# A change to a kernel

A Trainium2 kernel in raw Bass. Each change is traced through the code before it is run; then its result is given, and at the end why.

## The inputs

From the reference program:

~~~python
kernel_name = 'mk_early_fusion_embed_d2_tok_img768_r4_f64e65'
~~~

The reference program's inputs, by name, type and shape:

~~~text
x: float32 [8, 2, 128, 128]
x_txt: int32 [8, 128]
mask_BS_i2_0: int32 [8, 128]
L0_tok_proj_w: float32 [192, 512]
L0_tok_proj_b: float32 [192]
L0_tok_pos_emb: float32 [1, 64, 192]
L0_txt_token_table: float32 [8000, 192]
L0_txt_segm_table: float32 [3, 192]
L0_attn_W_biv: float32 [192, 192]
L0_attn_b_biv: float32 [192]
L0_attn_W_decay: float32 [1, 192]
L0_attn_b_decay: float32 [1]
L0_attn_W_in: float32 [192, 192]
L0_attn_b_in: float32 [192]
L0_ffn_router_w: float32 [192, 8]
L0_ffn_router_b: float32 [8]
L0_ffn_w1: float32 [8, 192, 288]
L0_ffn_b1: float32 [8, 288]
L0_ffn_w2: float32 [8, 288, 192]
L0_ffn_b2: float32 [8, 192]
L1_attn_qkv_w: float32 [576, 192]
L1_attn_proj_w: float32 [192, 192]
L1_attn_proj_b: float32 [192]
L1_ffn_ln_gamma: float32 [192]
L1_ffn_ln_beta: float32 [192]
L1_ffn_router_w: float32 [192, 8]
L1_ffn_w1: float32 [8, 192, 768]
L1_ffn_w2: float32 [8, 768, 192]
~~~

## The kernel

This version passes the check below. Parts that the changes do not touch are left out, as marked.

~~~python
from contextlib import ExitStack
import numpy as np
import concourse.bass as bass
from concourse import mybir
F32 = mybir.dt.float32
BF16 = mybir.dt.bfloat16
I32 = mybir.dt.int32
U32 = mybir.dt.uint32
ALU = mybir.AluOpType
ACT = mybir.ActivationFunctionType
AX = mybir.AxisListType.X
P = 128
B, NPATCH, NTXT, D = 8, 64, 128, 192
T = NPATCH + NTXT
NTOK = B * T
NJ = NTOK // P
NPJ = B * NPATCH // P
KC = 96
NK = D // KC
PD = 512
VOCAB, NSEG = 8000, 3
NB = D // 3
NCH = 4
NE = 8
TOPK = 2
NA = TOPK * NJ
NT = NTOK * TOPK // P + NE - 1
HID0, HID1 = 288, 768
HC0, HC1 = 96, 128
NH, HD = 12, 16
ROWS = NTOK + P
EPS = 1e-5
TCH = 64
NCHUNK = T // TCH
RING = 4
NV = 5
TWO_PI = 2.0 * np.pi
C1 = 6.28125
C2 = TWO_PI - C1
MAGIC = 1.5 * 2.0 ** 23
PI_DOWN = 3.1415925
C_ID, C_TRI, C_ONE, C_IOTA, C_MASK = 0, P, 2 * P, 3 * P, 4 * P
KV = KC + KC // HD
C_THR = C_MASK + KV
C_RST = C_THR + NJ
C_TOK = C_RST + NE * NJ
C_PAD = C_TOK + 2 * NJ
C_EPS, C_HPI, C_PART, C_MAGIC = C_PAD + 1, C_PAD + 2, C_PAD + 3, C_PAD + 4
NCONST = C_MAGIC + 2
def build(nc, x, out):
    ctx = ExitStack()
    with ctx:
        def sb(name, shape, dt=F32):
            return ctx.enter_context(nc.sbuf_tensor(name, shape, dt))
        def sem(name):
            return ctx.enter_context(nc.semaphore(name))
        class Chain:
            def __init__(self, eng, s):
                self.eng, self.sem, self.n = eng, s, 0
            def __call__(self, ins):
                self.n += 1
                ins.then_inc(self.sem, 1)
                self.eng.wait_ge(self.sem, self.n)
        xd = nc.dram_tensor("xn_rows", [ROWS, D], F32, kind="Internal").ap()
        acc = [nc.dram_tensor(f"acc{p}", [ROWS, D], F32, kind="Internal").ap() for p in range(2)]
        sums_of = [acc, [out, out]]
        DIST = [2, 1]
# ... lines 68 to 73 left out
        xn = sb("xn", [P, NJ, D])
        a1 = sb("a1", [P, NJ, D])
# ... lines 76 to 119 left out
        def carve(reg, n):
            nonlocal o
            o += n
            return reg[:, o - n:o]
# ... lines 124 to 127 left out
        U = NCH * TCH
        def unit(n):
            v = carve(reg1, n * U)
            return v.rearrange("p (c a t) -> p c a t", c=n, a=NCH)
# ... lines 132 to 153 left out
        o = 0
        qT = carve(reg2, NK * NTOK)[0:KC, :].rearrange("p (g t) -> p g t", g=NK)
        kb = carve(reg2, NJ * D).rearrange("p (j n) -> p j n", j=NJ)
        vb = carve(reg2, NJ * NK * KV).rearrange("p (j n) -> p j n", n=KV)
        kvm = carve(reg2, 2 * 4 * KV)[0:KC, :].rearrange("p (i a n) -> p i a n", i=2, a=4)
        assert o <= NR2
        reg3 = sb("reg3", [P, NA * P])
        oneA = reg3[:, 0:NA * P // 2].bitcast(BF16).rearrange("p (a r) -> p a r", a=NA)
        oneT = reg3[:, NA * P // 2:NA * (P + 32) // 2].bitcast(BF16).rearrange("p (a q) -> p a q", a=NA)
        oneB = a1[:, :, :].rearrange("p j n -> p (j n)")[:, 0:NA * NV * 16].bitcast(BF16).rearrange(
            "p (a v q) -> p a v q", a=NA, v=NV)
        attT = reg3[0:KC + 1, 0:NK * NTOK].rearrange("p (g t) -> p g t", g=NK)
        att = a1
        o = 0
        hact = carve(reg3, HID1)
# ... lines 169 to 172 left out
        bank = [ctx.enter_context(nc.psum_tensor(f"bank{i}", [P, 512], F32)) for i in range(8)]
# ... lines 174 to 190 left out
        sq_ready = sem("sq_ready"); th2_ready = sem("th2_ready"); th_ready = sem("th_ready")
        rk_ready = sem("rk_ready"); turns_ready = sem("turns_ready"); seg_ev = sem("seg_ev"); hist_ready = sem("hist_ready"); y_ready = sem("y_ready"); trig_ready = sem("trig_ready")
        m_ready = sem("m_ready")
        scanned = sem("scanned"); back_mm = sem("back_mm")
        xd_written = sem("xd_written")
        lg_mm = sem("lg_mm"); ex_in = sem("ex_in"); ex_out = sem("ex_out"); msk_ready = sem("msk_ready")
        rank_mm = sem("rank_mm"); one_ready = sem("one_ready"); oneB_ready = sem("oneB_ready"); gate_ready = sem("gate_ready")
        slot_ready = sem("slot_ready"); oneP_ready = sem("oneP_ready"); gpart_ready = sem("gpart_ready"); inv_mm = sem("inv_mm")
        route_done = sem("route_done")
        gidx_ready = sem("gidx_ready"); sidx_ready = sem("sidx_ready")
        xs_ready = [sem(f"xs_ready{s}") for s in range(RING)]
        scat = [sem(f"scat{s}") for s in range(RING)]
        tx_mm = sem("tx_mm"); tx_ev = sem("tx_ev"); g1_mm = sem("g1_mm"); act_done = sem("act_done")
        w1r_act = sem("w1r_act"); w1r_dve = sem("w1r_dve")
        th_mm = sem("th_mm"); th_ev = sem("th_ev"); g2_mm = sem("g2_mm"); y_ev = sem("y_ev")
        acc_ld = [sem(f"acc_ld{g}") for g in range(2)]
        kv_mm = sem("kv_mm"); k_ev = sem("k_ev"); v_ev = sem("v_ev"); q_mm = sem("q_mm"); q_ev = sem("q_ev")
        bb_ready = sem("bb_ready"); bias_mm = sem("bias_mm"); rwg_ready = sem("rwg_ready")
        st_mm = sem("st_mm"); st_ev = sem("st_ev"); nd_mm = sem("nd_mm"); att_ready = sem("att_ready")
        at_mm = sem("at_mm"); at_ev = sem("at_ev")
        res_done = sem("res_done"); xt5_mm = sem("xt5_mm"); xT5_ready = sem("xT5_ready")
        pr_mm = sem("pr_mm"); stored = sem("stored")
        block = ctx.enter_context(nc.Block())
        NPAIR = NJ // 2
        NBP = B // 2
        LG_BANK = [6, 7, 5, 4]
        NAP = 8
        RECIP_AT = [3 * TCH // 8, TCH // 8, 0]
        XT_PASS = {1: 0, 2: 1, 3: 2}
        def trio(i):
            return [i, NPJ + 2 * i, NPJ + 2 * i + 1]
        GROUPS = {n: [list(range(4 * g, 4 * g + 4)) for g in range(3)] for n in (1, 2, 3)}
        GROUPS[4] = GROUPS[5] = [trio(i) for i in range(NBP)]
        def ln_sem(n, g):
            return (0, 3 * (n - 1) + g + 1) if n < 5 else (1, g + 1)
        def ln_cols(n, g):
            m = len(GROUPS[n][0])
            return slice(m * g, m * g + m)
        def tok_rows(dram, buf):
            dv = dram[0:NTOK, :].rearrange("(b t) n -> b t n", b=B)
            pairs = [(dv[a::2, 0:NPATCH, :].rearrange("b t n -> t b n"), buf[NPATCH * a:NPATCH * (a + 1), 0:NPJ, :])
                     for a in range(2)]
            pairs.append((dv[:, NPATCH:T, :].rearrange("b t n -> t b n"), buf[:, NPJ:NJ, :]))
            return pairs
        def prep_angle(eng, ns, link, c):
            tt, ts = ns.tensor_tensor, ns.tensor_scalar
            eng.wait_ge(sq_ready, c + 1)
            link(tt(th[:, 0], sq[:, 0], sq[:, 1], ALU.add))
            tt(th[:, 0], th[:, 0], sq[:, 2], ALU.add).then_inc(th2_ready, 1)
            eng.wait_ge(th_ready, c + 1)
            if c == 0:
                link(ts(yy[:, 0], th[:, 1], float(1.0 / TWO_PI), MAGIC, ALU.mult, ALU.add))
                ts(nn[:, 0], yy[:, 0], MAGIC, -C1, ALU.subtract, ALU.mult)
                link(ts(nn[:, 1], yy[:, 0], MAGIC, -C2, ALU.subtract, ALU.mult))
            else:
                eng.wait_ge(turns_ready, c)
            link(tt(nn[:, 0], nn[:, 0], th[:, 1], ALU.add))
            link(tt(yy[:, 0], nn[:, 0], nn[:, 1], ALU.add))
            ts(yy[:, 0], yy[:, 0], -PI_DOWN, PI_DOWN, ALU.max, ALU.min).then_inc(y_ready, 1)
        def prep_matrix(eng, ns, link, c):
            tt = ns.tensor_tensor
            t0 = c * TCH
            b3 = [P, 3, NCH, TCH]
            bb = biv[:, :, :, t0:t0 + TCH]
            eng.wait_ge(trig_ready, c + 1)
            d = dec[:, :, t0:t0 + TCH]
            tt(dd[:, 0], trig[:, 0], d, ALU.mult)
            link(tt(dd[:, 1], trig[:, 2], d, ALU.mult))
            eng.wait_ge(rk_ready, c + 1)
            tt(dd[:, 0], dd[:, 0], rk[:, 0], ALU.mult)
            link(tt(dd[:, 2], d, dd[:, 1], ALU.subtract))
# ... lines 262 to 268 left out
            def ent(r, cc):
                return Mt[:, t0:t0 + TCH, :, r, cc].rearrange("p t a -> p a t")
# ... lines 271 to 277 left out
            link(last)
            eng.sem_inc(m_ready, 1)
        def squares_of(act, c):
            t0 = c * TCH
            if c == 0:
                act.wait_ge(ev_dve, 3)
            else:
                act.wait_ge(ev_act, 12)
                act.wait_ge(m_ready, c)
            nc.scalar.activation(sq, biv[:, :, :, t0:t0 + TCH], ACT.Square).then_inc(sq_ready, 1)
        def theta_of(act, link, c):
            act.wait_ge(th2_ready, c + 1)
            ins = nc.scalar.activation(th[:, 1], th[:, 0], ACT.Sqrt)
            ins.then_inc(th_ready, 1)
            if c:
                act.wait_ge(th_ready, c + 1)
                link(nc.scalar.activation(yy[:, 0], th[:, 1], ACT.Identity, bias=con[:, C_MAGIC:C_MAGIC + 1],
                                          scale=float(1.0 / TWO_PI)))
                link(nc.scalar.activation(yy[:, 0], yy[:, 0], ACT.Identity, bias=con[:, C_MAGIC + 1:C_MAGIC + 2]))
                nc.scalar.activation(nn[:, 0], yy[:, 0], ACT.Copy, scale=-C1)
                nc.scalar.activation(nn[:, 1], yy[:, 0], ACT.Copy, scale=-C2).then_inc(turns_ready, 1)
        def trig_of(act, link, c):
            act.wait_ge(y_ready, c + 1)
            nc.scalar.activation(trig[:, 0], yy[:, 0], ACT.Sin)
            link(nc.scalar.activation(trig[:, 1], yy[:, 0], ACT.Abs))
            nc.scalar.activation(trig[:, 2], trig[:, 1], ACT.Sin, bias=con[:, C_HPI:C_HPI + 1],
                                 scale=-1.0).then_inc(trig_ready, 1)
        def recip_of(dve, V, link, c):
            dve.wait_ge(th_ready, c + 1)
            link(V.tensor_scalar(rk[:, 0], th[:, 1], 1e-8, None, ALU.max))
            V.reciprocal(rk[:, 0], rk[:, 0]).then_inc(rk_ready, 1)
        @block.sync
        def _(sp):
            sp.dma_start(projT, x["projT"].rearrange("(k p) n -> p k n", p=P)).then_inc(ld_patch, 16)
            sp.dma_start(patchT, x["patchT"].rearrange("(k p) t -> p k t", p=P)).then_inc(ld_patch, 16)
            sp.dma_start(con[:, :], x["consts"]).then_inc(ld_con, 16)
            for k in range(NK):
                sp.dma_start(wst[0:KC, k, :, :], x["wst"][k * KC:(k + 1) * KC, :, :]).then_inc(ld_wst, 16)
            sp.dma_start(wst[KC:KC + 1, 1, :, :], x["wst_b"]).then_inc(ld_wst, 16)
            sp.wait_ge(xn_ready, NJ)
            sp.wait_ge(zero_ready, 1)
            for p in range(2):
                sp.dma_start(acc[p].rearrange("(a p) n -> p a n", p=P),
                             zero.unsqueeze(1).to_broadcast([P, ROWS // P, D])).then_inc(zero_done, 16)
            sp.dma_start(xd[NTOK:ROWS, :], zero).then_inc(zero_done, 16)
            sp.dma_start(out[NTOK:ROWS, :], zero).then_inc(zero_done, 16)
            for e in range(NE):
                sp.dma_start(w1a[0:KC, e, :, :], x["w1a"][e].rearrange("(k p) f -> p k f", p=KC)).then_inc(ld_ffn0, 16)
                sp.dma_start(w2a[0:KC, e, :, :], x["w2a"][e].rearrange("(c p) n -> p c n", p=KC)).then_inc(ld_ffn0, 16)
            sp.dma_start(w1a[KC:KC + 1, :, 1, :], x["b1a"].rearrange("(a e) f -> a e f", a=1)).then_inc(ld_ffn0, 16)
            sp.dma_start(w2a[KC:KC + 1, :, 2, :], x["b2a"].rearrange("(a e) n -> a e n", a=1)).then_inc(ld_ffn0, 16)
            def write_rows(n):
                for dst, src in tok_rows(xd, xn):
                    sp.dma_start(dst, src).then_inc(xd_written, 16)
            def wait_scatters(l):
                for s in range(RING):
                    sp.wait_ge(scat[s], 16 * (sum(1 for i in range(NT) if i % RING == s) * (l + 1)))
            sp.wait_ge(xn_ready, 2 * NJ)
            write_rows(0)
            wait_scatters(0)
            for p, buf in enumerate((xn, a1)):
                for dr, sbuf in tok_rows(acc[p], buf):
                    sp.dma_start(sbuf, dr).then_inc(acc_ld[p], 16)
            for e in range(NE):
                sp.dma_start(w1b[:, e, :, :], x["w1b"][e].rearrange("(k p) f -> p k f", p=KC)).then_inc(ld_ffn1, 16)
                sp.dma_start(w2b[:, e, :, :], x["w2b"][e].rearrange("(c p) n -> p c n", p=HC1)).then_inc(ld_ffn1, 16)
            sp.wait_ge(xn5_ready, NJ)
            write_rows(1)
            sp.wait_ge(res_done, NBP)
            for dr, sbuf in tok_rows(out, h):
                sp.dma_start(dr, sbuf).then_inc(stored, 16)
            sp.wait_ge(stored, 16 * 3)
            wait_scatters(1)
        @block.gpsimd
        def _(pool):
            link = Chain(pool, pool_self)
            nc.gpsimd.memset(zero, 0.0).then_inc(zero_ready, 1)
            nc.gpsimd.memset(prod, 0.0)
            link(nc.gpsimd.memset(hist, 1.0))
            nc.gpsimd.memset(hist[:, 0, :, 0:3], 0.0).then_inc(hist_ready, 1)
            pool.wait_ge(ids_ready, 1)
            for b in range(B):
                pool.indirect_dma_start(xn[:, NPJ + b, :], None, x["table"],
                                        bass.IndirectOffsetOnAxis(ap=ids2[:, b:b + 1], axis=0)
                                        ).then_inc(gath[b // 2], 16)
            for c in range(1, NCHUNK):
                prep_angle(pool, nc.gpsimd, link, c)
                prep_matrix(pool, nc.gpsimd, link, c)
            def route_share(l):
                G = nc.gpsimd
                pool.wait_ge(gate_ready, l + 1)
                link(G.tensor_copy(valb[:, 2], gate[:, :, :]))
                link(G.tensor_tensor(gres[:, 0], gate[:, :, :], valb[:, 2], ALU.subtract))
                link(G.tensor_copy(valb[:, 3], gres[:, 0]))
                link(G.tensor_tensor(gres[:, 1], gres[:, 0], valb[:, 3], ALU.subtract))
                G.tensor_copy(valb[:, 4], gres[:, 1]).then_inc(gpart_ready, 1)
                pool.wait_ge(slot_ready, l + 1)
                for a in range(NAP):
                    G.tensor_scalar(oneA[:, a, :], iotab[:, :], slf[:, 2, a:a + 1], None,
                                    ALU.is_equal).then_inc(oneP_ready, 1)
            def expert_dma(l):
                base = {s: l * sum(1 for i in range(NT) if i % RING == s) for s in range(RING)}
                def gather(iv, s):
                    pool.wait_ge(gidx_ready, l * NT + iv * RING + s + 1)
                    pool.sem_inc(pool_turn, 1)
                    pool.indirect_dma_start(xs[:, s, :], None, xd,
                                            bass.IndirectOffsetOnAxis(ap=gidx[:, s:s + 1], axis=0)
                                            ).then_inc(xs_ready[s], 16)
                def scatter(iv, s):
                    i = iv * RING + s
                    pool.wait_ge(sidx_ready, l * NT + i + 1)
                    pool.wait_ge(y_ev, l * NT + i + 1)
                    s2 = (s - DIST[l]) % RING
                    n = base[s2] + iv + (1 if s >= DIST[l] else 0)
                    if not (isinstance(n, int) and n == 0):
                        pool.wait_ge(scat[s2], 16 * n)
                    pool.sem_inc(pool_turn, 1)
                    pool.indirect_dma_start(sums_of[l][s % 2],
                                            bass.IndirectOffsetOnAxis(ap=sidx[:, s:s + 1], axis=0),
                                            ys[:, s, :], None, compute_op=ALU.add).then_inc(scat[s], 16)
                pool.wait_ge(xd_written, 16 * 3 * (l + 1))
                pool.wait_ge(zero_done, 16 * 4)
                if l:
                    pool.wait_ge(stored, 16 * 3)
                for s in range(RING):
                    gather(0, s)
                for s in range(RING):
                    gather(1, s)
                    scatter(0, s)
                with pool.Fori(1, NT // RING - 1) as iv:
                    for s in range(RING):
                        gather(iv + 1, s)
                        scatter(iv, s)
                last = NT // RING - 1
                for s in range(RING):
                    if (last + 1) * RING + s < NT:
                        gather(last + 1, s)
                    scatter(last, s)
                for s in range(NT - (last + 1) * RING):
                    scatter(last + 1, s)
            for l in range(2):
                route_share(l)
                expert_dma(l)
        @block.scalar
        def _(act):
            link = Chain(act, act_self)
            act.dma_start(lab, x["labels"].partition_broadcast(NSEG)).then_inc(ld_lab, 16)
            act.dma_start(ids[:, :], x["ids"]).then_inc(ld_ids, 16)
            act.dma_start(segt[:, :], x["segm"]).then_inc(ld_seg, 16)
            act.dma_start(sinpos[:, :], x["sinpos"]).then_inc(ld_pos, 16)
            act.dma_start(bp[0:NPATCH, 0, :], x["pos"]).then_inc(ld_pos, 16)
            act.dma_start(bp[NPATCH:P, 0, :], x["pos"]).then_inc(ld_pos, 16)
            act.dma_start(bp[:, 1, :], x["projb"].partition_broadcast(P)).then_inc(ld_pos, 16)
            for k in range(NK):
                rows = slice(k * KC, (k + 1) * KC)
                act.dma_start(rw0[0:KC, k, :], x["rw0"][rows, :]).then_inc(ld_rt, 16)
                act.dma_start(rw1[0:KC, k, :], x["rw1"][rows, :]).then_inc(ld_rt, 16)
                act.dma_start(qkvw[:, k, :], x["qkvT"][rows, :]).then_inc(ld_attn, 16)
# ... lines 436 to 440 left out
            link(nc.scalar.activation(std[:, 0:1], con[:, C_EPS:C_EPS + 1], ACT.Sqrt))
            def ln_std(n, g):
                w, m = ln_sem(n, g)
                js = ln_cols(n, g)
                act.wait_ge(var_ready[w], m)
                nc.scalar.activation(std[:, js], mv[:, js, 1], ACT.Sqrt,
                                     bias=con[:, C_EPS:C_EPS + 1]).then_inc(std_ready[w], 1)
            def ln_norm(n, g, src):
                w, m = ln_sem(n, g)
                act.wait_ge(rstd_ready[w], m)
                done = xn_ready if n < 5 else xn5_ready
                for j, i in zip(GROUPS[n][g], range(NJ)[ln_cols(n, g)]):
                    nc.scalar.activation(xn[:, j, :], src[:, j, :], ACT.Identity,
                                         bias=nmr[:, i:i + 1], scale=rstd[:, i:i + 1]).then_inc(done, 1)
            def ln(n):
                for g in range(3):
                    ln_std(n, g)
                for g in range(3):
                    ln_norm(n, g, h)
            ln_std(1, 0)
            ln_norm(1, 0, h)
            ln_std(1, 1)
            ln_std(1, 2)
            ln_norm(1, 1, h)
            ln_norm(1, 2, h)
            def proj_evac(g, ccs=range(4)):
                for cc in ccs:
                    u = 4 * g + cc
                    act.wait_ge(proj_mm, u + 1)
                    ps = bank[2 + u % 6]
                    if g == 0:
                        halves = [(0, 0, 0, NPATCH), (1, 256, 0, NPATCH)]
                    else:
                        halves = [(g - 1, 0, NPATCH, T)]
                    for hf, col, t0, t1 in halves:
                        n = NCH * (t1 - t0)
                        pr = slice(64 * hf, 64 * hf + 64)
                        if cc == 3:
                            ins = nc.scalar.activation(
                                dec[pr, :, t0:t1], ps[pr, col:col + n].rearrange("p (a t) -> p a t", a=NCH),
                                ACT.Sigmoid)
                        else:
                            if g:
                                nc.scalar.activation(biv[pr, cc, :, t0:t1],
# ... lines 485 to 490 left out
            def xt_evac(q):
                act.wait_ge(xt_psum, q + 1)
                nc.scalar.activation(xT[0:KC, :, 256 * q:256 * q + 256],
                                     bank[q % 2][0:KC, :].rearrange("p (k t) -> p k t", k=NK),
                                     ACT.Copy).then_inc(xT_ready, 1)
# ... lines 496 to 508 left out
            def experts(l, func, hid):
                def copy_g(iv, s):
                    nc.scalar.activation(gidx[:, s:s + 1], idxs[:, bass.ds(iv * RING + s, 1)],
                                         ACT.Copy).then_inc(gidx_ready, 1)
                def copy_s(iv, s, first=False):
                    if not first:
                        act.wait_ge(scat[s], 16 * (per[s] * l + iv))
                    nc.scalar.activation(sidx[:, s:s + 1], idxs[:, bass.ds(iv * RING + s, 1)],
                                         ACT.Copy).then_inc(sidx_ready, 1)
                def nonlin(i, p):
                    act.wait_ge(g1_mm, l * NT + i + 1)
                    if hid == HID0:
                        nc.scalar.activation(hact[:, 0:hid], bank[2][:, 0:hid], func).then_inc(act_done, 1)
                    else:
                        half = hid // 2
                        nc.scalar.activation(hT2[:, p, 0:half], bank[2 + 2 * p][:, 0:half], func)
                        nc.scalar.activation(hT2[:, p, half:hid], bank[3 + 2 * p][:, 0:half],
                                             func).then_inc(act_done, 1)
                def copy_w(i, p):
                    e = act.value_load(et[0:1, bass.ds(i, 1)], min_val=0, max_val=NE - 1)
                    nc.scalar.activation(w1r[:, p, 1, :],
                                         w1b.rearrange("p e k f -> p (e k f)")[
                                             :, bass.ds(e * (NK * HID1) + HID1, HID1)],
                                         ACT.Copy).then_inc(w1r_act, 1)
                per = [sum(1 for i in range(NT) if i % RING == s) for s in range(RING)]
                act.wait_ge(route_done, l + 1)
                if l:
                    for s in range(RING):
                        act.wait_ge(scat[s], 16 * per[s])
                for s in range(RING):
                    copy_g(0, s)
                if l:
                    act.wait_ge(ld_ffn1, 16 * 2 * NE)
                    copy_w(0, 0)
                    copy_w(1, 1)
                nonlin(0, 0)
                def step(iv, s, first=False, g=True, more=True):
                    if g:
                        copy_g(iv + 1, s)
                    copy_s(iv, s, first=first)
                    if l and not (isinstance(iv, int) and iv * RING + s + 2 >= NT):
                        copy_w(iv * RING + s + 2, s % 2)
                    if more:
                        nonlin(iv * RING + s + 1, (s + 1) % 2)
                for s in range(RING):
                    step(0, s, first=True)
                last = NT // RING - 1
                with act.Fori(1, last) as iv:
                    for s in range(RING):
                        step(iv, s)
                for s in range(RING):
                    step(last, s, g=(last + 1) * RING + s < NT)
                for s in range(NT - (last + 1) * RING):
                    step(last + 1, s, g=False, more=(last + 1) * RING + s + 1 < NT)
            ln(2)
            act.wait_ge(ex_in, 1)
            nc.scalar.activation(ex[:, :, :], ex[:, :, :], ACT.Exp).then_inc(ex_out, 1)
            experts(0, ACT.Gelu, HID0)
            ln(3)
            for u in range(NJ // 2):
                act.wait_ge(kv_mm, u + 1)
                nc.scalar.activation(vb[:, 4 * u:4 * u + 4, 0:KC],
                                     bank[4 + u % 2][:, 0:2 * D].rearrange("p (a n) -> p a n", a=4),
                                     ACT.Copy).then_inc(v_ev, 1)
            def att_evac(i):
                act.wait_ge(at_mm, i + 1)
                t = NPJ + 2 * i
                nc.scalar.activation(attT[0:KC, :, t * P:(t + 2) * P],
                                     bank[5][0:KC, :].rearrange("p (g t) -> p g t", g=NK), ACT.Copy).then_inc(at_ev, 1)
                nc.scalar.activation(attT[0:KC, :, i * P:(i + 1) * P],
                                     bank[6][0:KC, 0:2 * P].rearrange("p (g t) -> p g t", g=NK),
                                     ACT.Copy).then_inc(at_ev, 1)
            att_evac(0)
            ln_std(4, 0)
            att_evac(1)
            for i in range(NBP):
                if i + 1 < NBP:
                    ln_norm(4, i, h)
                    ln_std(4, i + 1)
                    if i + 2 < NBP:
                        att_evac(i + 2)
                    ln_std(5, i)
                    ln_norm(5, i, xn)
                else:
                    ln_norm(4, i, h)
                    ln_std(5, i)
                    ln_norm(5, i, xn)
            act.wait_ge(ex_in, 2)
            nc.scalar.activation(ex[:, :, :], ex[:, :, :], ACT.Exp).then_inc(ex_out, 1)
            experts(1, ACT.Silu, HID1)
        @block.vector
        def _(dve):
            link = Chain(dve, dve_self)
            V = nc.vector
# ... lines 603 to 616 left out
            def ln_start(n, g, src):
                w, _ = ln_sem(n, g)
                cols = list(zip(GROUPS[n][g], range(NJ)[ln_cols(n, g)]))
                for j, i in cols:
                    last = V.bn_stats(st[:, i, :], src[:, j, :])
                link(last)
                for j, i in cols:
                    last = V.bn_aggr(mv[:, i, :], st[:, i, :])
                last.then_inc(var_ready[w], 1)
            def ln_end(n, g):
                w, m = ln_sem(n, g)
                js = ln_cols(n, g)
                dve.wait_ge(std_ready[w], m)
                link(V.reciprocal(rstd[:, js], std[:, js]))
                V.scalar_tensor_tensor(out=nmr[:, js], in0=mv[:, js, 0], scalar=-1.0, in1=rstd[:, js],
                                       op0=ALU.mult, op1=ALU.mult).then_inc(rstd_ready[w], 1)
            def ln(n):
                for g in range(3):
                    ln_start(n, g, h)
                    if g:
                        ln_end(n, g - 1)
                ln_end(n, 2)
            def xt_evac_pair(n, q):
                dve.wait_ge(xt_psum, XT_PASS[n] * NPAIR + q + 1)
                V.tensor_copy(xT[0:KC, :, 256 * q:256 * q + 256],
                              bank[q % 2][0:KC, :].rearrange("p (k t) -> p k t", k=NK)).then_inc(xT_ready, 1)
            def xt_evac(n):
                for q in range(NPAIR):
                    xt_evac_pair(n, q)
            for q in range(2):
                dve.wait_ge(patch_mm, q + 1)
                last = V.tensor_tensor(h[:, 2 * q:2 * q + 2, :],
                                       bank[q][:, 0:2 * D].rearrange("p (a n) -> p a n", a=2),
                                       bp[:, 0:1, :].to_broadcast([P, 2, D]), ALU.add)
# ... lines 651 to 661 left out
            for q in range(4):
                dve.wait_ge(gath[q], 32)
                js = slice(NPJ + 2 * q, NPJ + 2 * q + 2)
                last = V.tensor_tensor(h[:, js, :], h[:, js, :], xn[:, js, :], ALU.add)
            link(last)
            ln_start(1, 1, h)
# ... lines 668 to 673 left out
            for c in range(3):
                dve.wait_ge(proj_mm, c + 1)
                for hf in range(2):
                    ins = V.tensor_copy(biv[64 * hf:64 * hf + 64, c, :, 0:NPATCH],
                                        bank[2 + c][0:64, 256 * hf:256 * hf + 256].rearrange("p (a t) -> p a t", a=NCH))
                ins.then_inc(ev_dve, 1)
# ... lines 680 to 687 left out
            def steps(t0, n):
                for t in range(t0, t0 + n):
                    for half in range(2):
                        ch = slice(2 * half, 2 * half + 2)
                        if t:
                            dve.wait_ge(scan_self[half], 2 * t)
# ... lines 694 to 820 left out
            def experts(l, hid, hc):
                nhc = hid // hc
                per = [sum(1 for i in range(NT) if i % RING == s) for s in range(RING)]
                def evac_x(i, p):
                    dve.wait_ge(tx_mm, l * NT + i + 1)
                    dst = xTs[0:KC, p, :, :]
                    src = bank[p][0:KC, 0:2 * P].rearrange("p (k t) -> p k t", k=NK)
                    if l == 0:
                        V.tensor_copy(dst, src).then_inc(tx_ev, 1)
                    else:
                        V.tensor_scalar(dst[:, 0, :], src[:, 0, :], gb[:, 0, 0:1], gb[:, 1, 0:1], ALU.mult, ALU.add)
                        V.tensor_scalar(dst[:, 1, :], src[:, 1, :], gb[:, 0, 1:2], gb[:, 1, 1:2],
                                        ALU.mult, ALU.add).then_inc(tx_ev, 1)
                def copy_w(i, p):
                    e = dve.value_load(et[0:1, bass.ds(i, 1)], min_val=0, max_val=NE - 1)
                    V.tensor_copy(w1r[:, p, 0, :],
                                  w1b.rearrange("p e k f -> p (e k f)")[:, bass.ds(e * (NK * HID1), HID1)]
                                  ).then_inc(w1r_dve, 1)
                def evac_h(i):
                    dve.wait_ge(th_mm, l * NT + i + 1)
                    V.tensor_copy(hTs[0:hc, 0:nhc * P], bank[4][0:hc, 0:nhc * P]).then_inc(th_ev, 1)
                def evac_y(iv, s, first=False):
                    i = iv * RING + s
                    dve.wait_ge(g2_mm, l * NT + i + 1)
                    if not first:
                        dve.wait_ge(scat[s], 16 * (per[s] * l + iv))
                    V.tensor_scalar(ys[:, s, :], bank[6][:, 0:D], gs[:, bass.ds(i, 1)], None,
                                    ALU.mult).then_inc(y_ev, 1)
                if l:
                    dve.wait_ge(ld_ffn1, 16 * 2 * NE)
                for p in range(2):
                    if l:
                        copy_w(p, p)
                    evac_x(p, p)
                def step(iv, s, first=False, xx=True):
                    if l == 0:
                        evac_h(iv * RING + s)
                    if xx:
                        evac_x(iv * RING + s + 2, s % 2)
                        if l:
                            copy_w(iv * RING + s + 2, s % 2)
                    evac_y(iv, s, first=first)
                for s in range(RING):
                    step(0, s, first=(l == 0))
                last = NT // RING - 1
                with dve.Fori(1, last) as iv:
                    for s in range(RING):
                        step(iv, s)
                for s in range(RING):
                    step(last, s, xx=last * RING + s + 2 < NT)
                for s in range(NT - (last + 1) * RING):
                    step(last + 1, s, xx=(last + 1) * RING + s + 2 < NT)
            def add_acc():
                for p, buf in enumerate((xn, a1)):
                    dve.wait_ge(acc_ld[p], 16 * 3)
                    link(V.tensor_tensor(h[:, :, :], h[:, :, :], buf[:, :, :], ALU.add))
            ln(2)
            xt_evac(2)
            route(0)
            V.memset(hTs[KC:KC + 1, 0:3 * P], 1.0)
            experts(0, HID0, HC0)
            add_acc()
            V.tensor_scalar(xTs[0:KC, 0, 0, :], con[0:KC, C_ONE:C_ONE + P], gb[:, 1, 0:1], None, ALU.mult)
            V.tensor_scalar(xTs[0:KC, 0, 1, :], con[0:KC, C_ONE:C_ONE + P], gb[:, 1, 1:2], None,
                            ALU.mult).then_inc(bb_ready, 1)
            V.tensor_scalar(rwg[0:KC, 0, :], rw1[0:KC, 0, :], gb[:, 0, 0:1], None, ALU.mult)
            V.tensor_scalar(rwg[0:KC, 1, :], rw1[0:KC, 1, :], gb[:, 0, 1:2], None, ALU.mult)
            ln(3)
            V.memset(vb[:, :, KC:KV], 1.0)
            V.memset(attT[KC:KC + 1, 1, :], 1.0)
            xt_evac(3)
            dve.wait_ge(bias_mm, 1)
            V.tensor_copy(rwg[KC:KC + 1, 1, :], bank[7][KC:KC + 1, 0:NE]).then_inc(rwg_ready, 1)
            def kv_evac(u):
                dve.wait_ge(kv_mm, u + 1)
                V.tensor_scalar(kb[:, 2 * u:2 * u + 2, :], bank[2 + u % 2][:, 0:2 * D].rearrange("p (j n) -> p j n", j=2),
                                0.0, float(HD) ** -0.5, ALU.max, ALU.add).then_inc(k_ev, 1)
            def q_evac(u):
                g, m = u // 2, u % 2
                dve.wait_ge(q_mm, u + 1)
                V.tensor_scalar(qT[:, m, 512 * g:512 * g + 512], bank[u % 2 + 6][0:KC, :], 0.0,
                                float(HD) ** -0.5, ALU.max, ALU.add).then_inc(q_ev, 1)
            def state(i):
                dve.wait_ge(st_mm, i + 1)
                if i >= 2:
                    dve.wait_ge(nd_mm, i - 1)
                for a in range(2):
                    ins = V.tensor_tensor(kvm[:, i % 2, 2 * a:2 * a + 2],
                                          bank[a][0:KC, 0:2 * KV].rearrange("p (g n) -> p g n", g=NK),
                                          con[0:KC, C_MASK:C_MASK + KV].unsqueeze(1).to_broadcast([KC, NK, KV]),
                                          ALU.mult)
                ins.then_inc(st_ev, 1)
            def ratio(i):
                dve.wait_ge(nd_mm, i + 1)
                txt = bank[2][:, 0:4 * KV].rearrange("p (a n) -> p a n", a=4)
                pat = bank[3][:, 0:2 * KV].rearrange("p (a n) -> p a n", a=2)
                hg = KC // HD
                zz = z[:, :, :].rearrange("p j (a n) -> p (j a) n", n=hg)
                V.tensor_scalar(zz[:, 2:6], txt[:, :, KC:KV], 1e-6, None, ALU.add)
                link(V.tensor_scalar(zz[:, 0:2], pat[:, :, KC:KV], 1e-6, None, ALU.add))
                link(V.reciprocal(z[:, :, :], z[:, :, :]))
                t = NPJ + 2 * i
# ... lines 923 to 928 left out
            def add_att(i):
                dve.wait_ge(pr_mm, i + 1)
                t = NPJ + 2 * i
                V.tensor_tensor(h[:, i, :], h[:, i, :], bank[4][:, 0:D], ALU.add).then_inc(h_ready, 1)
                V.tensor_tensor(h[:, t:t + 2, :], h[:, t:t + 2, :],
                                bank[7][:, 0:2 * D].rearrange("p (j n) -> p j n", j=2), ALU.add).then_inc(h_ready, 1)
                dve.wait_ge(h_ready, 2 + 2 * i + 2)
                ln_start(4, i, h)
            def residual(i):
                dve.wait_ge(xn_ready, 3 * NJ + 3 * i + 3)
                t = NPJ + 2 * i
                ln_start(5, i, xn)
                V.tensor_tensor(h[:, i, :], h[:, i, :], xn[:, i, :], ALU.add)
                V.tensor_tensor(h[:, t:t + 2, :], h[:, t:t + 2, :], xn[:, t:t + 2, :], ALU.add).then_inc(res_done, 1)
            def xt5_evac(i):
                dve.wait_ge(xt5_mm, i + 1)
                t = NPJ + 2 * i
                b0, b1 = (bank[0], bank[2]) if i % 2 == 0 else (bank[3], bank[1])
                V.tensor_copy(xT[0:KC, :, t * P:(t + 2) * P], b0[0:KC, :].rearrange("p (k t) -> p k t", k=NK))
                V.tensor_copy(xT[0:KC, :, i * P:(i + 1) * P],
                              b1[0:KC, 0:2 * P].rearrange("p (k t) -> p k t", k=NK)).then_inc(xT5_ready, 1)
# ... lines 950 to 989 left out
        def _(pe):
            MM = nc.tensor.matmul
            def rows(k, biased=True):
                return KC + 1 if (k == NK - 1 and biased) else KC
# ... lines 994 to 1010 left out
            def t_pair(n, q):
                m = XT_PASS[n]
                pe.wait_ge(xn_ready, (n - 1) * NJ + 2 * q + 2)
                if m * NPAIR + q >= 2:
                    pe.wait_ge(xT_ready, m * NPAIR + q - 1)
                for k in range(NK):
                    for jj in range(2):
                        ins = nc.tensor.transpose(bank[q % 2][0:KC, (2 * k + jj) * P:(2 * k + jj + 1) * P],
                                                  xn[:, 2 * q + jj, k * KC:(k + 1) * KC], ident)
                ins.then_inc(xt_psum, 1)
            def transposes(n):
                for q in range(NPAIR):
                    t_pair(n, q)
# ... lines 1024 to 1052 left out
            def experts(l, hid, hc, w1, w2, biased):
# ... lines 1054 to 1056 left out
                def expert_of(i):
                    return pe.value_load(et[0:1, bass.ds(i, 1)], min_val=0, max_val=NE - 1)
                def t_x(iv, s):
                    per = sum(1 for i in range(NT) if i % RING == s)
                    i = iv * RING + s
                    pe.wait_ge(xs_ready[s], 16 * (l * per + iv + 1))
                    for k in range(NK):
                        ins = nc.tensor.transpose(bank[s % 2][0:KC, k * P:(k + 1) * P],
                                                  xs[:, s, k * KC:(k + 1) * KC], ident)
                    ins.then_inc(tx_mm, 1)
# ... lines 1067 to 1084 left out
                def t_h(i):
                    pe.wait_ge(act_done, l * NT + i + 1)
                    for c in range(nhc):
                        ins = nc.tensor.transpose(bank[4][0:hc, c * P:(c + 1) * P], hact[:, c * hc:(c + 1) * hc], ident)
                    ins.then_inc(th_mm, 1)
# ... lines 1090 to 1103 left out
                pe.wait_ge(ones_ready, 1)
                pe.wait_ge(ld_ffn0 if l == 0 else ld_ffn1, 16 * (2 * NE + 2) if l == 0 else 16 * 2 * NE)
                t_x(0, 0)
                t_x(0, 1)
                g1(0, 0, expert_of(0))
                def step(iv, s, e, n_left):
                    i = iv * RING + s
                    if n_left > 2:
                        t_x(iv + (s + 2) // RING, (s + 2) % RING)
                    if l == 0:
                        t_h(i)
                    nxt = None
                    if n_left > 1:
                        nxt = expert_of(i + 1)
                        g1(i + 1, (s + 1) % 2, nxt)
                    g2(i, s % 2, e)
                    return nxt
# ... lines 1121 to 1159 left out
            for q in range(2):
                for c in range(3):
                    for a in range(2):
                        ins = MM(bank[q][NPATCH * a:NPATCH * (a + 1), c * P:(c + 1) * P],
                                 hist[:, 1:NPATCH + 1, 2 * q + a, c], ident, start=True, stop=True)
                ins.then_inc(back_mm, 1)
            for ch in range(NCH):
                for c in range(3):
                    ins = nc.tensor.transpose(bank[2 + ch][:, c * P:(c + 1) * P], hist[:, NPATCH + 1:T + 1, ch, c],
                                              ident)
                ins.then_inc(back_mm, 1)
# ... lines 1171 to 1183 left out
            def kv_mms(u):
                pe.wait_ge(xT_ready, 2 * NPAIR + u + 1)
                if u >= 2:
                    pe.wait_ge(k_ev, u - 1)
                    pe.wait_ge(v_ev, u - 1)
                for w in range(2):
                    for jj in range(2):
                        j = 2 * u + jj
                        for k in range(NK):
                            ins = MM(bank[2 + 2 * w + u % 2][:, jj * D:(jj + 1) * D], xT[0:KC, k, j * P:(j + 1) * P],
                                     qkvw[:, k, (1 + w) * D:(2 + w) * D], start=(k == 0), stop=(k == NK - 1))
                ins.then_inc(kv_mm, 1)
            def q_mms(u):
                g, m = u // 2, u % 2
                if u >= 2:
                    pe.wait_ge(q_ev, u - 1)
                if u == 1:
                    pe.wait_ge(rwg_ready, 1)
                for k in range(NK):
                    ins = MM(bank[u % 2 + 6][0:KC, :], qkvw[:, k, m * KC:(m + 1) * KC],
                             xT[0:KC, k, 512 * g:512 * g + 512], start=(k == 0), stop=(k == NK - 1))
                ins.then_inc(q_mm, 1)
            def sums(i):
                pe.wait_ge(k_ev, 3 + i)
                pe.wait_ge(v_ev, 3 + i)
                if i == 0:
                    pe.wait_ge(xT_ready, 3 * NPAIR)
                else:
                    pe.wait_ge(st_ev, i)
                for a in range(2):
                    b = 2 * i + a
                    ph = slice(NPATCH * a, NPATCH * a + NPATCH)
                    for g in range(NK):
                        o_ = bank[a][0:KC, g * KV:(g + 1) * KV]
                        MM(o_, kb[:, NPJ + b, g * KC:(g + 1) * KC], vb[:, 2 * (NPJ + b) + g, :], start=True, stop=False)
                        ins = MM(o_, kb[ph, i, g * KC:(g + 1) * KC], vb[ph, 2 * i + g, :], start=False, stop=True)
                ins.then_inc(st_mm, 1)
            def numden(i):
                pe.wait_ge(st_ev, i + 1)
                pe.wait_ge(q_ev, 2 * (1 + i // 2) + 2)
                if i == 0:
                    pe.wait_ge(k_ev, 6)
                    pe.wait_ge(v_ev, 6)
                else:
                    pe.wait_ge(att_ready, 2 * i)
                for a in range(2):
                    for g in range(NK):
                        q0 = P * i + NPATCH * a
                        MM(bank[3][NPATCH * a:NPATCH * (a + 1), g * KV:(g + 1) * KV], qT[:, g, q0:q0 + NPATCH],
                           kvm[:, i % 2, 2 * a + g, :], start=True, stop=True)
                for a in range(2):
                    for g in range(NK):
                        q0 = P * (NPJ + 2 * i + a)
                        ins = MM(bank[2][:, (2 * a + g) * KV:(2 * a + g + 1) * KV], qT[:, g, q0:q0 + P],
                                 kvm[:, i % 2, 2 * a + g, :], start=True, stop=True)
                ins.then_inc(nd_mm, 1)
            def t_trio(src, i, b0, b1):
                for k in range(NK):
                    for a in range(2):
                        nc.tensor.transpose(b0[0:KC, (2 * k + a) * P:(2 * k + a + 1) * P],
                                            src[:, NPJ + 2 * i + a, k * KC:(k + 1) * KC], ident)
                    ins = nc.tensor.transpose(b1[0:KC, k * P:(k + 1) * P], src[:, i, k * KC:(k + 1) * KC], ident)
                return ins
            def t_att(i):
                pe.wait_ge(att_ready, 2 * i + 2)
                if i == 0:
                    pe.wait_ge(q_ev, 6)
                else:
                    pe.wait_ge(at_ev, 2 * i)
                t_trio(att, i, bank[5], bank[6]).then_inc(at_mm, 1)
            def out_proj(i):
                pe.wait_ge(at_ev, 2 * i + 2)
                if i:
                    pe.wait_ge(h_ready, 2 + 2 * i)
                for n, (bk, j) in enumerate(zip((bank[4][:, 0:D], bank[7][:, 0:D], bank[7][:, D:2 * D]), trio(i))):
                    for g in range(NK):
                        ins = MM(bk, attT[0:rows(g), g, j * P:(j + 1) * P], prw[0:rows(g), g, :],
                                 start=(g == 0), stop=(g == NK - 1))
                ins.then_inc(pr_mm, 1)
# ... lines 1263 to 1287 left out
            for i in range(NBP):
# ... lines 1289 to 1291 left out
                elif i >= 2:
                    pe.wait_ge(xT5_ready, i - 1)
                t_trio(xn, i, *((bank[0], bank[2]) if i % 2 == 0 else (bank[3], bank[1]))).then_inc(xt5_mm, 1)
                if i:
                    logits(1, i - 1)
# ... lines 1297 to 1329 left out
def kernel(**inp):
# ... lines 1331 to 1365 left out
    for k, v in arr.items():
        v = np.ascontiguousarray(v)
        arrays["in_" + k] = v
        aps[k] = nc.dram_tensor("in_" + k, v.shape, mybir.dt.from_np(v.dtype), kind="ExternalInput").ap()
    out = nc.dram_tensor("out", (ROWS, D), F32, kind="ExternalOutput").ap()
# ... lines 1371 to 1374 left out
~~~

## The check

Each version is built for the chip and then run in the instruction-level simulator with its race detector on. The run must end, and the outputs must be finite and agree with the reference within bounds. A version can fail by a data race, a semaphore race, a deadlock, NaN or inf, wrong values, a read of memory that it has not written, or a refusal by the build. The simulator fills memory that was never written with NaN and refuses most reads of bytes that still belong to an earlier tile.

## Change 1, to the kernel above

~~~diff
--- before.py
+++ after.py
@@ -203,7 +203,8 @@
         tx_mm = sem("tx_mm"); tx_ev = sem("tx_ev"); g1_mm = sem("g1_mm"); act_done = sem("act_done")
         w1r_act = sem("w1r_act"); w1r_dve = sem("w1r_dve")
         th_mm = sem("th_mm"); th_ev = sem("th_ev"); g2_mm = sem("g2_mm"); y_ev = sem("y_ev")
-        acc_ld = [sem(f"acc_ld{g}") for g in range(2)]
+        acc_ld = [sem(f"acc_ld{g}") for g in range(3)]
+        att_ones = sem("att_ones")
         kv_mm = sem("kv_mm"); k_ev = sem("k_ev"); v_ev = sem("v_ev"); q_mm = sem("q_mm"); q_ev = sem("q_ev")
         bb_ready = sem("bb_ready"); bias_mm = sem("bias_mm"); rwg_ready = sem("rwg_ready")
         st_mm = sem("st_mm"); st_ev = sem("st_ev"); nd_mm = sem("nd_mm"); att_ready = sem("att_ready")
@@ -306,6 +307,18 @@
             dve.wait_ge(th_ready, c + 1)
             link(V.tensor_scalar(rk[:, 0], th[:, 1], 1e-8, None, ALU.max))
             V.reciprocal(rk[:, 0], rk[:, 0]).then_inc(rk_ready, 1)
+        def wait_scatters(eng, l):
+            for s in range(RING):
+                eng.wait_ge(scat[s], 16 * (sum(1 for i in range(NT) if i % RING == s) * (l + 1)))
+        def load_acc(eng, p):
+            wait_scatters(eng, 0)
+            buf = (xn, a1)[p]
+            dv = acc[p][0:NTOK, :].rearrange("(b t) n -> b t n", b=B)
+            for dr, sbuf in tok_rows(acc[p], buf)[0:2]:
+                eng.dma_start(sbuf, dr).then_inc(acc_ld[0], 16)
+            for g in (1, 2):
+                eng.dma_start(buf[:, 4 * g:4 * g + 4, :],
+                              dv[4 * g - 4:4 * g, NPATCH:T, :].rearrange("b t n -> t b n")).then_inc(acc_ld[g], 16)
         @block.sync
         def _(sp):
             sp.dma_start(projT, x["projT"].rearrange("(k p) n -> p k n", p=P)).then_inc(ld_patch, 16)
@@ -329,15 +342,9 @@
             def write_rows(n):
                 for dst, src in tok_rows(xd, xn):
                     sp.dma_start(dst, src).then_inc(xd_written, 16)
-            def wait_scatters(l):
-                for s in range(RING):
-                    sp.wait_ge(scat[s], 16 * (sum(1 for i in range(NT) if i % RING == s) * (l + 1)))
             sp.wait_ge(xn_ready, 2 * NJ)
             write_rows(0)
-            wait_scatters(0)
-            for p, buf in enumerate((xn, a1)):
-                for dr, sbuf in tok_rows(acc[p], buf):
-                    sp.dma_start(sbuf, dr).then_inc(acc_ld[p], 16)
+            load_acc(sp, 0)
             for e in range(NE):
                 sp.dma_start(w1b[:, e, :, :], x["w1b"][e].rearrange("(k p) f -> p k f", p=KC)).then_inc(ld_ffn1, 16)
                 sp.dma_start(w2b[:, e, :, :], x["w2b"][e].rearrange("(c p) n -> p c n", p=HC1)).then_inc(ld_ffn1, 16)
@@ -347,7 +354,7 @@
             for dr, sbuf in tok_rows(out, h):
                 sp.dma_start(dr, sbuf).then_inc(stored, 16)
             sp.wait_ge(stored, 16 * 3)
-            wait_scatters(1)
+            wait_scatters(sp, 1)
         @block.gpsimd
         def _(pool):
             link = Chain(pool, pool_self)
@@ -415,9 +422,13 @@
                     scatter(last, s)
                 for s in range(NT - (last + 1) * RING):
                     scatter(last + 1, s)
-            for l in range(2):
-                route_share(l)
-                expert_dma(l)
+            route_share(0)
+            expert_dma(0)
+            wait_scatters(pool, 0)
+            link(nc.gpsimd.memset(vb[:, :, KC:KV], 1.0))
+            nc.gpsimd.memset(attT[KC:KC + 1, 1, :], 1.0).then_inc(att_ones, 1)
+            route_share(1)
+            expert_dma(1)
         @block.scalar
         def _(act):
             link = Chain(act, act_self)
@@ -453,10 +464,12 @@
                     nc.scalar.activation(xn[:, j, :], src[:, j, :], ACT.Identity,
                                          bias=nmr[:, i:i + 1], scale=rstd[:, i:i + 1]).then_inc(done, 1)
             def ln(n):
-                for g in range(3):
-                    ln_std(n, g)
-                for g in range(3):
-                    ln_norm(n, g, h)
+                ln_std(n, 0)
+                ln_std(n, 1)
+                ln_norm(n, 0, h)
+                ln_std(n, 2)
+                ln_norm(n, 1, h)
+                ln_norm(n, 2, h)
             ln_std(1, 0)
             ln_norm(1, 0, h)
             ln_std(1, 1)
@@ -564,6 +577,7 @@
             act.wait_ge(ex_in, 1)
             nc.scalar.activation(ex[:, :, :], ex[:, :, :], ACT.Exp).then_inc(ex_out, 1)
             experts(0, ACT.Gelu, HID0)
+            load_acc(act, 1)
             ln(3)
             for u in range(NJ // 2):
                 act.wait_ge(kv_mm, u + 1)
@@ -632,6 +646,8 @@
                                        op0=ALU.mult, op1=ALU.mult).then_inc(rstd_ready[w], 1)
             def ln(n):
                 for g in range(3):
+                    if n == 3:
+                        add_acc(g)
                     ln_start(n, g, h)
                     if g:
                         ln_end(n, g - 1)
@@ -870,24 +886,22 @@
                     step(last, s, xx=last * RING + s + 2 < NT)
                 for s in range(NT - (last + 1) * RING):
                     step(last + 1, s, xx=(last + 1) * RING + s + 2 < NT)
-            def add_acc():
-                for p, buf in enumerate((xn, a1)):
-                    dve.wait_ge(acc_ld[p], 16 * 3)
-                    link(V.tensor_tensor(h[:, :, :], h[:, :, :], buf[:, :, :], ALU.add))
+            def add_acc(g):
+                js = slice(4 * g, 4 * g + 4)
+                dve.wait_ge(acc_ld[g], 16 * (4 if g == 0 else 2))
+                for buf in (xn, a1):
+                    link(V.tensor_tensor(h[:, js, :], h[:, js, :], buf[:, js, :], ALU.add))
             ln(2)
             xt_evac(2)
             route(0)
             V.memset(hTs[KC:KC + 1, 0:3 * P], 1.0)
             experts(0, HID0, HC0)
-            add_acc()
             V.tensor_scalar(xTs[0:KC, 0, 0, :], con[0:KC, C_ONE:C_ONE + P], gb[:, 1, 0:1], None, ALU.mult)
             V.tensor_scalar(xTs[0:KC, 0, 1, :], con[0:KC, C_ONE:C_ONE + P], gb[:, 1, 1:2], None,
                             ALU.mult).then_inc(bb_ready, 1)
             V.tensor_scalar(rwg[0:KC, 0, :], rw1[0:KC, 0, :], gb[:, 0, 0:1], None, ALU.mult)
             V.tensor_scalar(rwg[0:KC, 1, :], rw1[0:KC, 1, :], gb[:, 0, 1:2], None, ALU.mult)
             ln(3)
-            V.memset(vb[:, :, KC:KV], 1.0)
-            V.memset(attT[KC:KC + 1, 1, :], 1.0)
             xt_evac(3)
             dve.wait_ge(bias_mm, 1)
             V.tensor_copy(rwg[KC:KC + 1, 1, :], bank[7][KC:KC + 1, 0:NE]).then_inc(rwg_ready, 1)
@@ -1204,6 +1218,7 @@
                              xT[0:KC, k, 512 * g:512 * g + 512], start=(k == 0), stop=(k == NK - 1))
                 ins.then_inc(q_mm, 1)
             def sums(i):
+                pe.wait_ge(att_ones, 1)
                 pe.wait_ge(k_ev, 3 + i)
                 pe.wait_ge(v_ev, 3 + i)
                 if i == 0:
~~~

### Trace

1. Hunks in order.
   - Semaphores: `acc_ld` grows from 2 to 3; `att_ones` is new.
   - Shared helpers: `wait_scatters(eng, l)` and `load_acc(eng, p)`, which moves `acc[p]` into `xn` or `a1` with increments by tile group.
   - sync: loads only p = 0.
   - gpsimd: waits for layer 0's scatters, then sets ones in `vb[:, :, KC:KV]` and `attT[KC:KC + 1, 1, :]`.
   - scalar: `ln` is reordered; `load_acc(act, 1)` comes before `ln(3)`.
   - vector: `add_acc(g)` runs inside `ln(3)`; the early `add_acc()` and two memsets are removed.
   - tensor: `sums` waits on `att_ones`.

2. Do the load shapes cover the same bytes? NPJ = 8*64/128 = 4, and NJ = 12. `tok_rows(...)[0:2]` gives the two patch halves, partitions 0:64 and 64:128 of tiles 0:4. For g = 1, `buf[:, 4:8, :]` takes `dv[0:4, 64:192]`, so tile 4+b gets batch b. For g = 2, tiles 8:12 take batches 4..7. Each side of a text DMA is [128, 4, 192]. All 12 tiles are written once, matching `GROUPS[3]`.

3. Do the counts on `acc_ld` match? Group 0 gets two DMAs from sync and two from scalar, 4*16 = 64; the wait is `16 * 4`. Groups 1 and 2 get one from each queue, 32; the wait is `16 * 2`. The Trainium skill warns that two DMAs in flight on one semaphore can fill an intermediate count with a mixture. Each wait here asks for the whole total ever posted, and no mixture of partial completions reaches that.

4. Is the scalar load into `a1` ordered behind earlier users? `oneB` lies over `a1` and is used for layer 0's routing. Scalar first waits for every `scat[s]` at its layer 0 total. A scatter needs `y_ev`, which needs `g2_mm`, which comes after routing on the tensor engine. The DRAM rows of `acc[1]` are complete at those totals too. These are the waits sync formerly made before this load, made now by the issuer itself.

5. Can a load into `xn` meet a normalisation write? `ln_norm(3, 0, h)` writes tiles 0:4 after `rstd_ready[0]` reaches 7. Vector reaches that increment only after `acc_ld[0]` >= 64 and both linked additions of group 0. Loads of tiles 8:12 may still be running, but they are other bytes. For groups 1 and 2, `add_acc(g)` precedes `ln_start(3, g)`, so the same reasoning holds. The buffer is free before the SP load as well: `xd_written` at 48 precedes layer 0's gathers, hence its scatters, and the pass 2 transposes precede the experts on PE.

6. Does the new `ln` order deadlock? For n = 3 the semaphore values are 7, 8, 9.
   - Vector: add 0, start 0; add 1, start 1, end 0; add 2, start 2, end 1; end 2.
   - Scalar: std 0, std 1, norm 0, std 2, norm 1, norm 2.
   - `ln_end(3, 0)` needs `std_ready` 7, given after var 7. Norm 0 needs rstd 7, which vector reaches after var 8 without any norm. Std 2 needs var 9, whose only route passes end 0 (std 7). End 1 needs std 8; end 2 needs std 9.
   - Scalar issues `load_acc(act, 1)` before this `ln`, so vector's `acc_ld` waits can be met.
   
   No cycle exists. For n = 2 the values are 4, 5, 6 with the same shape.

7. Does n = 2 lose protection because norm 0 now writes `xn[:, 0:4]` before std 2? Norm 0 still waits for rstd 4, given after `ln_start(2, 1, h)`. All vector work on `h` preceding `ln(2)` is already earlier in that stream. `ln_start` reads `h`, not `xn`. The `std` and `mv` columns are disjoint between groups, and `xn_ready` still counts tiles 0..11 in order, so `t_pair(2, q)` gets its tiles at 12+2q+2.

8. Which waits left with the early `add_acc()`? The four writes to `xTs` and `rwg` now follow `experts(0)` directly. Could the tensor engine still be reading `xTs`? The last `evac_y` waits `g2_mm` >= NT; NT = 2048*... needs correction.

9. Correction: NTOK = 8*192 = 1536, so NT = 1536*2/128 + 7 = 31. Slots 0, 1, 2 have 8 items and slot 3 has 7. The final `evac_y` waits `g2_mm` >= 31, and `g1(30)` is issued before `g2(30)`. The Trainium skill states that matmuls start and complete in program order, so the reads of `xTs` are over. The bias product then uses bank 7, away from bank 6 which `evac_y` reads; `bb_ready` also follows `evac_y` on vector. Where `gb` and `rw1` are first waited for is in omitted lines, and the removed `acc_ld` wait came only from the scatter chain, not from their loads.

10. Are the gpsimd memsets early for `vb`'s region? `qT` takes 3072, `kb` 2304, `vb` 24*102 = 2448 and `kvm` 816 words of `reg2`. What else is carved there is omitted. Pool waits for scat totals 128, 128, 128, 112, implying all 31 `y_ev` and so every layer 0 `g2` has finished. Expert weights, gathered rows and scatter sources are all dead at that point. Scalar's later `vb` write covers `0:KC`, disjoint from `96:102`. SP's `w1b`/`w2b` loads were previously not ordered against these memsets, and remain so.

11. Does the `attT` row survive? It is partition 96, words 1536..3071 of `reg3`. Attention evacuations write only partitions 0:96. Hidden activations of layer 0 have been consumed by the completion chain of step 10. Pool's layer 1 `oneA` writes wait for `gate_ready` 2 and `slot_ready` 2, after attention. A memset to SBUF from partition 96 is legal on gpsimd, and neither target is PSUM.

12. Who reads the ones? `sums(i)` reads all of `vb`; it waits `att_ones` >= 1. The preceding `link` orders the `vb` memset before the `attT` memset's increment, so one increment publishes both. `out_proj(i)` reads row KC only after `at_ev`, from attention computed through `sums`, `st_ev`, `nd_mm` and `att_ready`. The same wait therefore covers it. Pool reaches the memsets without depending on attention, ruling out a circular wait.

13. Weighing: the riskiest new access is the pool memset in the shared regions, closed by `wait_scatters(pool, 0)` before and `pe.wait_ge(att_ones, 1)` after. Next is the split accumulate load, closed by waits for full totals. The omitted carving of the regions leaves some residual doubt. No failure follows from the printed code, and the forecast is a pass.

Verdict before the run: it passes the check (chance of passing: 86 in 100).

### Result

The version passed the check.

## Why change 1 passed

A near version failed with a data race:

~~~text
RaceCondition: Serialization hazard (Pool instruction with Q7 core 6 writing SBUF partitions 96-111 then Pool instruction with Q7 core 0 writing SBUF partitions 96-111): the earlier instruction is Pool instruction #143 and engine Pool is only synchronized with Pool instructions through #80 when the current instruction issues; two Q7 cores both reading, or both writing, the same 16 SBUF partitions at the same time can corrupt data and hang the Pool engine (seen on trn2 hardware). Make the Pool engine wait for the earlier instruction's completion before it issues the current one.
Earlier instruction:
[cut]
~~~

From that version to this one:

~~~diff
--- before.py
+++ after.py
@@ -426,5 +426,5 @@
             expert_dma(0)
             wait_scatters(pool, 0)
-            nc.gpsimd.memset(vb[:, :, KC:KV], 1.0)
+            link(nc.gpsimd.memset(vb[:, :, KC:KV], 1.0))
             nc.gpsimd.memset(attT[KC:KC + 1, 1, :], 1.0).then_inc(att_ones, 1)
             route_share(1)
~~~

The easiest place to break is the pair of neighbouring Pool memsets. `vb[:, :, KC:KV]` starts at partition 0, so Q7 core 6 writes partitions 96-111. `attT[KC:KC + 1, 1, :]` starts at partition 96, so core 0 writes there. The cores are counted from the operand's start partition. The byte ranges are separate, but both cores write within the same 16 partitions.

In this version `link(nc.gpsimd.memset(vb[:, :, KC:KV], 1.0))` increments `pool_self` and makes Pool wait for that count before it issues the second memset. The near version lacks only that `link`. Its message names core 6, then core 0, both writing 96-111, with Pool synchronized only through #80 when the earlier instruction is #143. Instruction #143 is likely the `vb` memset, since the message does not print the operands.

The deciding rule, two cores both writing the same 16 partitions unordered, comes from the message. The Trainium skill's GPSIMD page supports the ground for it: consecutive Pool instructions are not a barrier between cores. The one `att_ones` increment vouches for both memsets, which `sums` relies on through `pe.wait_ge(att_ones, 1)`.

In the kernel before the change both memsets ran on the vector engine, so no Q7 cores were involved.

On a chip. No chip run of this version is shown, and a pass in the simulator leaves that open.

The trace in hindsight. The forecast was right, but the trace closed the main risk only in part. Step 12 named the deciding `link` and credited it with publishing both memsets through one increment. Step 11 found the partition 96 memset legal. Neither asked which Q7 core serves partition 96 in each memset, so the hazard that the near version met went untested. Step 9 on `gb` and `rw1`, its unstated premise that only `g1` reads `xTs`, and step 10 on what else lies in the `vb` region rest on left-out lines. The clean run settles those doubts for the checker only.

To carry over. When a memset or other compute write moves to Pool beside another Pool write, map each operand's partitions to Q7 cores from its own start partition. If different cores write the same 16 partitions, look for a wait on the first instruction's completion between them, even where the bytes are disjoint.
